# A change to a kernel

A Trainium2 kernel in raw Bass. Each change is traced through the code before it is run; then its result is given, and at the end why.

## The inputs

The reference program's inputs, by name, type and shape:

~~~text
x: float32 [8, 128, 512]
itok_B_0_23: int32 [8]
L0_cond_W: float32 [512, 512]
L0_cond_b: float32 [512]
L0_cond_lora_As: float32 [32, 512, 16]
L0_cond_lora_Bs: float32 [32, 16, 512]
L0_ffn_base_w: float32 [512, 512]
L0_ffn_base_b: float32 [512]
L0_ffn_A: float32 [64, 512]
L0_ffn_B: float32 [16, 512, 64]
L0_ffn_router_w: float32 [16, 512]
~~~

## The kernel

This version passes the check below. Parts that the changes do not touch are left out, as marked.

~~~python
from contextlib import ExitStack
import concourse.bass as bass
from concourse import mybir
F32 = mybir.dt.float32
F32R = mybir.dt.float32r
I32 = mybir.dt.int32
ALU = mybir.AluOpType
ACT = mybir.ActivationFunctionType
AX_X = mybir.AxisListType.X
P = 128
NT = 8
D = 512
KC = D // P
R = 16
RH = 64
E = 16
SMALL = RH + E
W2N = D + SMALL
MVN = R + W2N
MVA = MVN + R
W2H = W2N // 2
MVH = MVN // 2
BANK = 512
GN = E * RH
GC = GN // P
GH = GC // 2
SLOTS = 32
AL = 2 * KC * R
LORA_SCALE = 2.0
DELTA_SCALE = 0.5
TOPW_EPS = 1e-6
HR = 4 * R
HT = HR + 2
NB = 3
FOLDS = (2, 1, 0, 3)
W_LEFT, W_RIGHT = slice(0, D // 2), slice(D // 2, D)
W2_LEFT, W2_RIGHT = slice(D, D + W2H), slice(D + W2H, D + W2N)
WARM_UP = 13
ACT_TABLES = 2
def adaln_ffn_kernel(nc, x_t, x_n, w_cat, tables, slots, b1, b2, experts, out):
    with ExitStack() as ctx:
        def sb(name, shape, dt=F32):
            return ctx.enter_context(nc.sbuf_tensor(name, shape, dt))
        def bank(name, shape=(P, D)):
            return ctx.enter_context(nc.psum_tensor(name, list(shape), F32))
        def sem(name):
            return ctx.enter_context(nc.semaphore(name))
        xt_raw = sb("xt_raw", [P, NT, KC * P])
        xn = sb("xn", [P, NT, D])
        w_raw_all = sb("w_raw_all", [P, KC * (D + W2N)])
        w_raw = w_raw_all[:, :].rearrange("p (k n) -> p k n", k=KC)
# ... lines 52 to 59 left out
        w_hi = w_hi_all[:, :].rearrange("p (k n) -> p k n", k=KC)
        w_lo = w_lo_all[:, :].rearrange("p (k n) -> p k n", k=KC)
# ... lines 62 to 65 left out
        c_hi = sb("c_hi", [P, W2N], F32R)
        c_lo = sb("c_lo", [P, W2N], F32R)
        bias_part = sb("bias_part", [P, W2N])
        bp_hi = sb("bp_hi", [P, W2N], F32R)
        bp_lo = sb("bp_lo", [P, W2N], F32R)
        bias_hi = sb("bias_hi", [1, W2N], F32R)
        bias_lo = sb("bias_lo", [1, W2N], F32R)
        c_stack = sb("c_stack", [HT, NT, W2N], F32R)
        e_hi = sb("e_hi", [P, GC, D], F32R)
        e_lo = sb("e_lo", [P, GC, D], F32R)
        x_hi = sb("x_hi", [P, 2, KC, P], F32R)
        x_lo = sb("x_lo", [P, 2, KC, P], F32R)
        ident = sb("ident", [P, P])
        ones = sb("ones", [P, P], F32R)
        zeros = e_hi[:, 0, 0:2 * P]
        h_stack = sb("h_stack", [P, HT])
        ht = sb("ht", [HT, 2, P], F32R)
        routed = sb("routed", [P, 2, SMALL])
        neg_max = sb("neg_max", [P, 1])
        probs = sb("probs", [P, E + 8])
        prob_sum = sb("prob_sum", [P, 1])
# ... lines 87 to 95 left out
        gt_hi = w_hi_all[:, 0:2 * GC * P].rearrange("p (a j n) -> p a j n", a=2, j=GC)
        gt_lo = w_lo_all[:, 0:2 * GC * P].rearrange("p (a j n) -> p a j n", a=2, j=GC)
        spill = nc.dram_tensor("spill", (NT, 2, GC, P), F32, kind="Internal").ap()
        c_spill = nc.dram_tensor("c_spill", (NT, R, 4, W2N), F32, kind="Internal").ap()
        pairs = [bank(f"pair{n}", (P, 2 * BANK)) for n in range(4)]
        ps_c = pairs[1]
        ps_b = pairs[2]
        ps_z = pairs[0:2]
        ps_d = [pairs[2][:, 0:BANK], pairs[2][:, BANK:]]
        ps_warm = pairs[3][:, BANK:BANK + 2 * P]
        ps_ht = pairs[3][0:HT, 0:P]
        ps_rt = pairs[3][0:SMALL, P:2 * P]
        rest = pairs[3][:, BANK:BANK + E + 8]
        picked = pairs[3][:, BANK + 2 * E:BANK + 3 * E]
        ps_last = [ps_d[1][:, 0:D // 2], pairs[0][:, 0:D // 2]]
        def w2_cols(ps):
            return ps[:, BANK - W2H:BANK + W2H]
        a_cols = (slice(0, R), slice(MVN, MVA))
        z_lora = (BANK - MVH, BANK + MVH - R)
        z_small = (BANK - MVH + R, BANK - MVH)
# ... lines 116 to 127 left out
        in_xt = [sem("in_xt_first"), sem("in_xt_next"), sem("in_xt_rest")]
        in_exp = [sem(f"in_exp{q}") for q in range(4)]
        in_xn = [sem("in_xn_first"), sem("in_xn_next"), sem("in_xn_rest")]
        stacked = [sem(f"stacked{t}") for t in range(NT)]
        stacked_bias = sem("stacked_bias")
        c_spilled = sem("c_spilled")
        spilled = [sem(f"spilled{n}") for n in range(NB)]
        doubled = [sem(f"doubled{n}") for n in range(NB)]
        spread = [sem(f"spread{n}") for n in range(NB)]
# ... lines 137 to 139 left out
        wh_done = sem("wh_done")
        wl_first = sem("wl_first")
        wl_done = sem("wl_done")
# ... lines 143 to 145 left out
        ph_done = sem("ph_done")
        pl_done = sem("pl_done")
        pe_c = sem("pe_c")
        ch_done = sem("ch_done")
        cl_done = sem("cl_done")
        bias_step = sem("bias_step")
        bph_done = sem("bph_done")
        bpl_done = sem("bpl_done")
        pe_bias = sem("pe_bias")
        bh_done = sem("bh_done")
        bl_done = sem("bl_done")
        eh_done = sem("eh_done")
        el_pool_done = sem("el_pool_done")
        el_done = sem("el_done")
        warm = sem("warm")
        pe_warm = sem("pe_warm")
        consts = sem("consts")
        xh_done = sem("xh_done")
        lah_done = sem("lah_done")
        xl_early = sem("xl_early")
        x_done = sem("x_done")
        pe_first = sem("pe_first")
        pe_x = sem("pe_x")
        hh_done = sem("hh_done")
        hl_done = sem("hl_done")
        pe_ht = sem("pe_ht")
        ht_done = sem("ht_done")
        pe_z = sem("pe_z")
        small_done = sem("small_done")
        max_done = sem("max_done")
        exp_done = sem("exp_done")
# ... lines 177 to 195 left out
        def _(sp):
# ... lines 197 to 206 left out
            sp.dma_start(xt_raw[:, 0:2, :], x_t[:, 0:2, :]).then_inc(in_xt[0], 16)
            sp.wait_ge(in_slots, 16)
            for t in range(NT - ACT_TABLES):
                slot = sp.value_load(slot_row[0:1, t:t + 1], min_val=0, max_val=SLOTS - 1)
                src = tables[bass.ds(slot, 1), :, :].rearrange("o p n -> p (o n)")
                sp.dma_start(lora_raw[:, t, :], src).then_inc(in_lora, 16)
            for n, (part, done) in enumerate(((bias_hi, bh_done), (bias_lo, bl_done))):
                sp.wait_ge(done, 1)
                sp.dma_start(c_stack[HR + n:HR + n + 1, :, :].bitcast(F32),
                             part[0:1, :].unsqueeze(1).to_broadcast([1, NT, W2N]).bitcast(F32)
                             ).then_inc(stacked_bias, 16)
            for part, done, rows in ((c_hi, ch_done, 0), (c_lo, cl_done, 2)):
                sp.wait_ge(done, 1)
                for n in range(rows, rows + 2):
                    sp.dma_start(c_stack[n:HR:4, 0, :].bitcast(F32),
                                 part[0:R, :].bitcast(F32)).then_inc(stacked[0], 16)
            sp.wait_ge(c_spilled, 32)
            for t in range(1, NT):
                sp.dma_start(c_stack[0:HR, t, :].bitcast(F32),
                             c_spill[t].rearrange("r m n -> (r m) n")).then_inc(stacked[t], 16)
            def spread_routing(t):
                b = t % NB
                sp.wait_ge(wc_done, t + 1)
                sp.dma_start(spill[t].rearrange("a j n -> (a j) n"), weight_cols[:, b, :]).then_inc(spilled[b], 16)
                sp.wait_ge(rt_done, t + 1)
                sp.dma_start(hidden[RH:P, b, :], hidden[0:RH, b, :]).then_inc(doubled[b], 16)
                sp.wait_ge(spilled[b], 16 * (t // NB + 1))
                if t >= NB:
                    sp.wait_ge(g_done, 2 * (t - NB) + 2)
                for a in range(2):
                    sp.dma_start(weight_rows[a * RH:(a + 1) * RH, b, :, :],
                                 spill[t, a].partition_broadcast(RH)).then_inc(spread[b], 16)
            def store(t):
                sp.wait_ge(out_done, t + 1)
                sp.dma_start(out[t], xn[:, t, :]).then_inc(stored, 16)
            for t in range(NB):
                spread_routing(t)
            for t in range(NT - 1):
                if t >= 1:
# ... lines 246 to 255 left out
        def _(pool):
            pool.memset(ident[:, :], 0.0).then_inc(consts, 1)
            pool.wait_ge(consts, 1)
            pool.affine_select(out=ident[:, :], in_=ident[:, :], compare_op=ALU.not_equal, fill=1.0,
                               base=0, pattern=[[-1, P]], channel_multiplier=1).then_inc(consts, 1)
            pool.memset(ones[:, :].bitcast(F32), 1.0).then_inc(consts, 1)
            pool.memset(probs[:, E:E + 8], -1.0).then_inc(consts, 1)
            pool.memset(h_stack[:, HR:HT], 1.0).then_inc(consts, 1)
            def x_lo_part(t):
                par = t % 2
                pool.wait_ge(xh_done, t + 1)
                pool.tensor_tensor(x_lo[:, par].rearrange("p k n -> p (k n)"), xt_raw[:, t, :],
                                   x_hi[:, par].rearrange("p k n -> p (k n)").bitcast(F32),
                                   ALU.subtract).then_inc(x_done, 1)
            def lora_a_parts(t):
                cols = a_cols[t % 2]
                la = lora_raw[:, t, 0:KC * R].rearrange("p (k r) -> p k r", k=KC)
                pool.wait_ge(in_lora, 16 * NT)
                if t >= 2:
                    pool.wait_ge(pe_first, t - 1)
                pool.tensor_copy(p_hi[:, :, cols], la).then_inc(lah_done, 1)
                pool.wait_ge(lah_done, t + 1)
                pool.tensor_tensor(p_lo[:, :, cols], la, p_hi[:, :, cols].bitcast(F32),
                                   ALU.subtract).then_inc(x_done, 1)
            def split_experts_lo(q):
                js = slice(q * GC // 4, (q + 1) * GC // 4)
                pool.wait_ge(eh_done, q + 1)
                pool.tensor_tensor(e_lo[:, js, :], exp_raw[:, js, :], e_hi[:, js, :].bitcast(F32),
                                   ALU.subtract).then_inc(el_pool_done, 1)
            lora_a_parts(0)
            lora_a_parts(1)
            x_lo_part(2)
            lora_a_parts(2)
# ... lines 289 to 296 left out
        def _(act):
# ... lines 298 to 309 left out
            def x_hi_part(t):
                par = t % 2
                if t >= 2:
                    act.wait_ge(pe_x, t - 1)
                nc.scalar.activation(x_hi[:, par].rearrange("p k n -> p (k n)"), xt_raw[:, t, :],
                                     ACT.Copy).then_inc(xh_done, 1)
            def split_experts(q):
                js = slice(q * GC // 4, (q + 1) * GC // 4)
                act.wait_ge(in_exp[q], 16)
                nc.scalar.activation(e_hi[:, js, :], exp_raw[:, js, :], ACT.Copy).then_inc(eh_done, 1)
            def folded_hi(n):
                act.wait_ge(pe_p, n + 1)
                nc.scalar.activation(p_hi[:, FOLDS[n], R:MVN], w2_cols(pairs[FOLDS[n]]),
                                     ACT.Copy).then_inc(ph_done, 1)
            def load_experts(q):
                js = slice(q * GC // 4, (q + 1) * GC // 4)
                act.dma_start(exp_raw[:, js, :], experts[:, js, :]).then_inc(in_exp[q], 16)
            act.wait_ge(in_xt[0], 16)
            x_hi_part(0)
            x_hi_part(1)
            load_experts(0)
            load_experts(1)
            act.dma_start(xt_raw[:, 2:4, :], x_t[:, 2:4, :]).then_inc(in_xt[1], 16)
            load_experts(2)
            act.dma_start(xn[:, 0:2, :], x_n[:, 0:2, :]).then_inc(in_xn[0], 16)
            load_experts(3)
            act.wait_ge(bias_step, KC + 1)
            nc.scalar.activation(bp_hi[:, :], bias_part[:, :], ACT.Copy).then_inc(bph_done, 1)
            folded_hi(0)
            act.wait_ge(in_lora, 16 * NT)
            nc.scalar.activation(lb_hi[:, :, :].rearrange("p k (t r) -> p t k r", t=NT),
                                 lora_raw[:, :, KC * R:AL].rearrange("p t (k r) -> p t k r", k=KC),
                                 ACT.Copy).then_inc(lbh_done, 1)
            for n in range(1, KC):
                folded_hi(n)
            act.wait_ge(pe_bias, 1)
            nc.scalar.activation(bias_hi[:, :], w2_cols(ps_b)[0:1, :], ACT.Copy).then_inc(bh_done, 1)
            act.wait_ge(pe_warm, 1)
            split_experts(0)
            split_experts(1)
            act.wait_ge(pe_c, 1)
            nc.scalar.activation(c_hi[:, :], w2_cols(ps_c), ACT.Copy).then_inc(ch_done, 1)
            for n, (part, done) in enumerate(((c_hi, ch_done), (c_lo, cl_done))):
                act.wait_ge(done, 1)
                act.dma_start(c_spill[:, :, 2 * n:2 * n + 2, :].rearrange("t r a n -> (t r) a n"),
                              part[:, :].unsqueeze(1).to_broadcast([P, 2, W2N]).bitcast(F32)
                              ).then_inc(c_spilled, 16)
            h_parts = h_stack[:, 0:HR].rearrange("p (r a b) -> p a b r", a=2, b=2)
            def lora_hi(t):
                z = z_lora[t % 2]
                act.wait_ge(pe_first, t + 1)
                if t >= 1:
                    act.wait_ge(pe_ht, t)
                src = ps_z[t % 2][:, z:z + R].unsqueeze(1).to_broadcast([P, 2, R])
                nc.scalar.activation(h_parts[:, :, 0, :].bitcast(F32R), src, ACT.Copy, scale=LORA_SCALE).then_inc(hh_done, 1)
            def lora_t(t):
                act.wait_ge(pe_ht, t + 1)
                if t >= 2:
                    act.wait_ge(pe_z, t - 1)
                else:
                    act.wait_ge(consts, 5)
                nc.scalar.activation(ht[:, t % 2, :], ps_ht, ACT.Copy).then_inc(ht_done, 1)
            def exps(t):
                act.wait_ge(small_done, t + 1)
                act.wait_ge(max_done, t + 1)
                if t >= 1:
                    act.wait_ge(picked_done, t)
                    act.wait_ge(den0_done, t)
                else:
                    act.wait_ge(consts, 5)
                nc.scalar.activation(probs[:, 0:E], routed[:, t % 2, RH:SMALL], ACT.Exp,
                                     bias=neg_max[:, 0:1],
                                     accum_out=prob_sum[:, 0:1]).then_inc(exp_done, 1)
            def routing_rows(t):
                b = t % NB
                act.wait_ge(pe_rt, t + 1)
                if t >= NB:
                    act.wait_ge(spilled[b], 16 * (t // NB))
                    act.wait_ge(g_done, 2 * (t - NB) + 2)
                nc.scalar.activation(weight_cols[:, b, :], ps_rt[RH:SMALL, :], ACT.Copy).then_inc(wc_done, 1)
                nc.scalar.activation(hidden[0:RH, b, :], ps_rt[0:RH, :], ACT.Copy).then_inc(rt_done, 1)
            def g_hi(t, half):
                js = slice(half * GH, (half + 1) * GH)
                act.wait_ge(g_done, 2 * t + half + 1)
                if t >= 2:
                    act.wait_ge(pe_d, t - 1)
                nc.scalar.activation(gt_hi[:, t % 2, js, :], g[:, js, :], ACT.Copy).then_inc(gh_done, 1)
            lora_hi(0)
            split_experts(2)
            act.wait_ge(in_xt[1], 16)
            lora_t(0)
            act.dma_start(xt_raw[:, 4:NT, :], x_t[:, 4:NT, :]).then_inc(in_xt[2], 16)
            act.dma_start(xn[:, 2:4, :], x_n[:, 2:4, :]).then_inc(in_xn[1], 16)
            x_hi_part(2)
            lora_hi(1)
            exps(0)
            lora_t(1)
            split_experts(3)
            x_hi_part(3)
            lora_hi(2)
            routing_rows(0)
            exps(1)
            act.wait_ge(in_xt[2], 16)
            lora_t(2)
            x_hi_part(4)
            lora_hi(3)
            routing_rows(1)
            exps(2)
            lora_t(3)
            g_hi(0, 0)
            g_hi(0, 1)
            act.dma_start(xn[:, 4:NT, :], x_n[:, 4:NT, :]).then_inc(in_xn[2], 16)
            lora_hi(4)
            routing_rows(2)
            exps(3)
# ... lines 425 to 437 left out
        @block.vector
        def _(dve):
            nc.vector.memset(zeros.bitcast(F32), 0.0).then_inc(warm, 1)
            dve.wait_ge(in_w2_left, 16)
            nc.vector.tensor_copy(w_hi[:, 0, W2_LEFT], w_raw[:, 0, W2_LEFT]).then_inc(wh_first, 1)
            dve.wait_ge(in_w2_right, 16)
            nc.vector.tensor_copy(w_hi[:, 0, W2_RIGHT], w_raw[:, 0, W2_RIGHT]).then_inc(wh_first, 1)
            dve.wait_ge(wh_first, 2)
            nc.vector.tensor_tensor(w_lo[:, 0, D:], w_raw[:, 0, D:], w_hi[:, 0, D:].bitcast(F32),
                                    ALU.subtract).then_inc(wl_first, 1)
            dve.wait_ge(wh_left, 1)
            dve.wait_ge(wh_done, 1)
            nc.vector.tensor_tensor(w_lo[:, 0, 0:D], w_raw[:, 0, 0:D], w_hi[:, 0, 0:D].bitcast(F32),
                                    ALU.subtract).then_inc(wl_done, 1)
            def bias_part_of(k):
                if k == 0:
                    dve.wait_ge(in_b, 32)
                    nc.vector.tensor_scalar(bias_part[:, :], w_raw[:, 0, D:], b1_col[:, 0:1], None,
                                            ALU.mult).then_inc(bias_step, 1)
                    dve.wait_ge(bias_step, 1)
                    nc.vector.tensor_tensor(bias_part[0:1, SMALL:], bias_part[0:1, SMALL:], b2_row[0:1, :],
                                            ALU.add).then_inc(bias_step, 1)
                else:
                    dve.wait_ge(bias_step, k + 1)
                    nc.vector.scalar_tensor_tensor(out=bias_part[:, :], in0=w_raw[:, k, D:],
                                                   scalar=b1_col[:, k:k + 1], in1=bias_part[:, :],
                                                   op0=ALU.mult, op1=ALU.add).then_inc(bias_step, 1)
            for k in range(1, KC):
                dve.wait_ge(wh_done, k + 1)
                nc.vector.tensor_tensor(w_lo[:, k, :], w_raw[:, k, :], w_hi[:, k, :].bitcast(F32),
                                        ALU.subtract).then_inc(wl_done, 1)
            for k in range(KC):
                bias_part_of(k)
            def folded_lo(n):
                dve.wait_ge(ph_done, n + 1)
                m = FOLDS[n]
                nc.vector.tensor_tensor(p_lo[:, m, R:MVN], w2_cols(pairs[m]),
                                        p_hi[:, m, R:MVN].bitcast(F32), ALU.subtract).then_inc(pl_done, 1)
            def split_experts_lo(q):
                js = slice(q * GC // 4, (q + 1) * GC // 4)
                dve.wait_ge(eh_done, q + 1)
                nc.vector.tensor_tensor(e_lo[:, js, :], exp_raw[:, js, :], e_hi[:, js, :].bitcast(F32),
                                        ALU.subtract).then_inc(el_done, 1)
            folded_lo(0)
            dve.wait_ge(bph_done, 1)
            nc.vector.tensor_tensor(bp_lo[:, :], bias_part[:, :], bp_hi[:, :].bitcast(F32),
                                    ALU.subtract).then_inc(bpl_done, 1)
            folded_lo(1)
            dve.wait_ge(lbh_done, 1)
            nc.vector.tensor_tensor(lb_lo[:, :, :].rearrange("p k (t r) -> p t k r", t=NT),
                                    lora_raw[:, :, KC * R:AL].rearrange("p t (k r) -> p t k r", k=KC),
                                    lb_hi[:, :, :].rearrange("p k (t r) -> p t k r", t=NT).bitcast(F32),
                                    ALU.subtract).then_inc(lbl_done, 1)
            for n in range(2, KC):
                folded_lo(n)
            for t in range(2):
                dve.wait_ge(xh_done, t + 1)
                nc.vector.tensor_tensor(x_lo[:, t].rearrange("p k n -> p (k n)"), xt_raw[:, t, :],
                                        x_hi[:, t].rearrange("p k n -> p (k n)").bitcast(F32),
                                        ALU.subtract).then_inc(xl_early, 1)
            dve.wait_ge(bh_done, 1)
            nc.vector.tensor_tensor(bias_lo[:, :], w2_cols(ps_b)[0:1, :], bias_hi[:, :].bitcast(F32),
                                    ALU.subtract).then_inc(bl_done, 1)
            dve.wait_ge(ch_done, 1)
            nc.vector.tensor_tensor(c_lo[:, :], w2_cols(ps_c), c_hi[:, :].bitcast(F32),
                                    ALU.subtract).then_inc(cl_done, 1)
            h_parts = h_stack[:, 0:HR].rearrange("p (r a b) -> p a b r", a=2, b=2)
            def lora_lo(t):
                z = z_lora[t % 2]
                dve.wait_ge(hh_done, t + 1)
                nc.vector.scalar_tensor_tensor(
                    out=h_parts[:, :, 1, :].bitcast(F32R),
                    in0=ps_z[t % 2][:, z:z + R].unsqueeze(1).to_broadcast([P, 2, R]),
                    scalar=LORA_SCALE, in1=h_parts[:, :, 0, :],
                    op0=ALU.mult, op1=ALU.subtract).then_inc(hl_done, 1)
            def read_z(t):
                par = t % 2
                dve.wait_ge(pe_z, t + 1)
                if t >= 2:
                    dve.wait_ge(pe_rt, t - 1)
                if t >= 1:
                    dve.wait_ge(exp_done, t)
                nc.vector.tensor_copy(routed[:, par, :],
                                      ps_z[par][:, z_small[par]:z_base[par]]).then_inc(small_done, 1)
                dve.wait_ge(small_done, t + 1)
                nc.vector.tensor_reduce(neg_max[:, :], routed[:, par, RH:SMALL], AX_X, ALU.max,
                                        negate=True).then_inc(max_done, 1)
                dve.wait_ge(in_xn[min(t // 2, 2)], 16)
                nc.vector.tensor_tensor(xn[:, t, :], ps_z[par][:, z_base[par]:z_base[par] + D], xn[:, t, :],
                                        ALU.add).then_inc(acc_done, 1)
            def route(t):
                dve.wait_ge(consts, 5)
                dve.wait_ge(exp_done, t + 1)
                nc.vector.max(top8[:, :], probs[:, :]).then_inc(top_done, 1)
                dve.wait_ge(top_done, t + 1)
# ... lines 533 to 550 left out
            def weigh(t, half):
                b = t % NB
                js = slice(half * GH, (half + 1) * GH)
                if half == 0:
                    dve.wait_ge(doubled[b], 16 * (t // NB + 1))
                    dve.wait_ge(spread[b], 32 * (t // NB + 1))
                    if t == 0:
                        dve.wait_ge(el_done, 2)
                        dve.wait_ge(el_pool_done, 2)
                if t >= 1:
                    dve.wait_ge(gh_done, 2 * (t - 1) + half + 1)
                    dve.wait_ge(gl_done, 2 * (t - 1) + half + 1)
                nc.vector.tensor_tensor(g[:, js, :], weight_rows[:, b, js, :],
                                        hidden[:, b, :].unsqueeze(1).to_broadcast([P, GH, P]),
                                        ALU.mult).then_inc(g_done, 1)
# ... lines 566 to 571 left out
            def finish(t):
                dve.wait_ge(pe_d, t + 1)
                dve.wait_ge(acc_done, t + 1)
                nc.vector.tensor_tensor(xn[:, t, :], ps_d[t % 2], xn[:, t, :], ALU.add).then_inc(out_done, 1)
            split_experts_lo(0)
            lora_lo(0)
            split_experts_lo(1)
            read_z(0)
            lora_lo(1)
            route(0)
            read_z(1)
            lora_lo(2)
            route(1)
            read_z(2)
            lora_lo(3)
            route(2)
            weigh(0, 0)
            weigh(0, 1)
# ... lines 590 to 614 left out
        def _(pe):
            def mm(out_ap, lhs, rhs, first, last):
                return nc.tensor.matmul(out_ap, lhs, rhs, start=first, stop=last)
            def halves(pair, lo_col, border, lhs, rhs, first, last):
                mm(pair[:, lo_col:BANK], lhs, rhs[:, 0:border], first, last)
                n = rhs.shape[-1] - border
                return mm(pair[:, BANK:BANK + n], lhs, rhs[:, border:], first, last)
# ... lines 622 to 654 left out
            def fold_last(m):
                fold_pass(m, KC - 1, w_hi, w_hi, False, False)
                fold_pass(m, KC - 1, w_hi, w_lo, False, False)
                fold_pass(m, KC - 1, w_lo, w_hi, False, True).then_inc(pe_p, 1)
            pe.wait_ge(wh_done, KC)
            pe.wait_ge(wl_done, KC)
            for m in FOLDS:
                fold_last(m)
            pe.wait_ge(consts, 5)
            pe.wait_ge(bph_done, 1)
            pe.wait_ge(bpl_done, 1)
            pe.wait_ge(pl_done, 1)
            halves(ps_b, BANK - W2H, W2H, ones[:, :], bp_hi[:, :], True, False)
            halves(ps_b, BANK - W2H, W2H, ones[:, :], bp_lo[:, :], False, True).then_inc(pe_bias, 1)
            pe.wait_ge(lbh_done, 1)
            pe.wait_ge(lbl_done, 1)
            pe.wait_ge(pl_done, 2)
            for k in range(KC):
                for n, (lhs, rhs) in enumerate(((lb_hi, w_hi), (lb_hi, w_lo), (lb_lo, w_hi))):
                    last = halves(ps_c, BANK - W2H, W2H, lhs[:, k, :], rhs[:, k, D:],
                                  k == 0 and n == 0, k == KC - 1 and n == 2)
            last.then_inc(pe_c, 1)
            def x_first(t):
                if t < 2:
                    pe.wait_ge(xl_early, t + 1)
                    pe.wait_ge(x_done, t + 1)
                else:
                    pe.wait_ge(x_done, 2 * t)
                if t >= 2:
                    pe.wait_ge(acc_done, t - 1)
                elif t == 1:
                    pe.wait_ge(cl_done, 1)
                out_cols, cols = first_half[t % 2]
                x_side(t, out_cols, cols).then_inc(pe_first, 1)
            def x_other(t):
                out_cols, cols = other_half[t % 2]
                x_side(t, out_cols, cols).then_inc(pe_x, 1)
            def x_side(t, out_cols, cols):
                par = t % 2
                for k in range(KC):
                    if t == 0 and k == 0:
                        pe.wait_ge(pl_done, KC)
                    for n, (lhs, rhs) in enumerate(((x_hi, p_hi), (x_hi, p_lo), (x_lo, p_hi))):
                        last = mm(ps_z[par][:, out_cols], lhs[:, par, k, :], rhs[:, k, cols],
                                  k == 0 and n == 0, k == KC - 1 and n == 2)
                return last
            def lora_transpose(t):
                pe.wait_ge(hh_done, t + 1)
                pe.wait_ge(hl_done, t + 1)
                if t == 0:
                    pe.wait_ge(pl_done, KC)
                else:
                    pe.wait_ge(ht_done, t)
                if t >= 2:
                    pe.wait_ge(rt_done, t - 1)
                nc.tensor.transpose(ps_ht, h_stack[:, :], ident[:, :]).then_inc(pe_ht, 1)
            def lora_product(t):
                par = t % 2
                pe.wait_ge(ht_done, t + 1)
                pe.wait_ge(stacked[t], 64 if t == 0 else 16)
                if t == 0:
                    pe.wait_ge(stacked_bias, 32)
                border = BANK - z_small[par]
                nc.tensor.matmul(ps_z[par][:, z_small[par]:BANK], ht[:, par, :], c_stack[:, t, 0:border],
                                 start=False, stop=True, skip_group_check=True)
                nc.tensor.matmul(ps_z[par][:, BANK:BANK + W2N - border], ht[:, par, :], c_stack[:, t, border:],
                                 start=False, stop=True, skip_group_check=True).then_inc(pe_z, 1)
            def routing_transpose(t):
                pe.wait_ge(weights_done, t + 1)
                if t >= 1:
                    pe.wait_ge(rt_done, t)
                pe.wait_ge(ht_done, min(t + 2, NT))
                nc.tensor.transpose(ps_rt, routed[:, t % 2, :], ident[:, :]).then_inc(pe_rt, 1)
# ... lines 728 to 757 left out
                experts_part(7)
            x_first(0)
            x_other(0)
            lora_transpose(0)
            x_first(1)
            lora_product(0)
            x_other(1)
            lora_transpose(1)
            x_first(2)
            lora_product(1)
            routing_transpose(0)
            x_other(2)
            lora_transpose(2)
            x_first(3)
# ... lines 772 to 778 left out
            pe.wait_ge(eh_done, 4)
            pe.wait_ge(el_done, 2)
            pe.wait_ge(el_pool_done, 2)
            pe.wait_ge(bl_done, 1)
            for t in range(NT - 1):
                iteration(t)
            pe.wait_ge(acc_done, NT - 1)
# ... lines 786 to 788 left out
def kernel(x, itok_B_0_23, L0_cond_W, L0_cond_b, L0_cond_lora_As, L0_cond_lora_Bs, L0_ffn_base_w,
# ... lines 790 to 795 left out
    x_t = c(x.reshape(NT, P, KC, P).transpose(3, 0, 2, 1).reshape(P, NT, KC * P))
    x_n = c(x.transpose(1, 0, 2))
# ... lines 798 to 811 left out
    aps = [nc.dram_tensor(n, v.shape, mybir.dt.from_np(v.dtype), kind="ExternalInput").ap()
           for n, v in arrays.items()]
    out = nc.dram_tensor("out", (NT, P, D), F32, kind="ExternalOutput").ap()
# ... lines 815 to 818 left out
~~~

## The check

Each version is built for the chip and then run in the instruction-level simulator with its race detector on. The run must end, and the outputs must be finite and agree with the reference within bounds. A version can fail by a data race, a semaphore race, a deadlock, NaN or inf, wrong values, a read of memory that it has not written, or a refusal by the build. The simulator fills memory that was never written with NaN and refuses most reads of bytes that still belong to an earlier tile.

## Change 1, to the kernel above

~~~diff
--- before.py
+++ after.py
@@ -32,7 +32,7 @@
 HR = 4 * R
 HT = HR + 2
 NB = 3
-FOLDS = (2, 1, 0, 3)
+FOLDS = (1, 0, 2, 3)
 W_LEFT, W_RIGHT = slice(0, D // 2), slice(D // 2, D)
 W2_LEFT, W2_RIGHT = slice(D, D + W2H), slice(D + W2H, D + W2N)
 WARM_UP = 13
@@ -68,8 +68,8 @@
         bias_part = sb("bias_part", [P, W2N])
         bp_hi = sb("bp_hi", [P, W2N], F32R)
         bp_lo = sb("bp_lo", [P, W2N], F32R)
-        bias_hi = sb("bias_hi", [1, W2N], F32R)
-        bias_lo = sb("bias_lo", [1, W2N], F32R)
+        bias_hi = sb("bias_hi", [HT, W2N], F32R)
+        low_row = sb("low_row", [HT, 1])
         c_stack = sb("c_stack", [HT, NT, W2N], F32R)
         e_hi = sb("e_hi", [P, GC, D], F32R)
         e_lo = sb("e_lo", [P, GC, D], F32R)
@@ -80,6 +80,9 @@
         zeros = e_hi[:, 0, 0:2 * P]
         h_stack = sb("h_stack", [P, HT])
         ht = sb("ht", [HT, 2, P], F32R)
+        h_first = sb("h_first", [P, P])
+        ht_first_hi = sb("ht_first_hi", [P, P], F32R)
+        ht_first_lo = sb("ht_first_lo", [P, P], F32R)
         routed = sb("routed", [P, 2, SMALL])
         neg_max = sb("neg_max", [P, 1])
         probs = sb("probs", [P, E + 8])
@@ -96,7 +99,6 @@
         gt_hi = w_hi_all[:, 0:2 * GC * P].rearrange("p (a j n) -> p a j n", a=2, j=GC)
         gt_lo = w_lo_all[:, 0:2 * GC * P].rearrange("p (a j n) -> p a j n", a=2, j=GC)
         spill = nc.dram_tensor("spill", (NT, 2, GC, P), F32, kind="Internal").ap()
-        c_spill = nc.dram_tensor("c_spill", (NT, R, 4, W2N), F32, kind="Internal").ap()
         pairs = [bank(f"pair{n}", (P, 2 * BANK)) for n in range(4)]
         ps_c = pairs[1]
         ps_b = pairs[2]
@@ -104,6 +106,7 @@
         ps_d = [pairs[2][:, 0:BANK], pairs[2][:, BANK:]]
         ps_warm = pairs[3][:, BANK:BANK + 2 * P]
         ps_ht = pairs[3][0:HT, 0:P]
+        ps_ht_first = pairs[3][:, 0:P]
         ps_rt = pairs[3][0:SMALL, P:2 * P]
         rest = pairs[3][:, BANK:BANK + E + 8]
         picked = pairs[3][:, BANK + 2 * E:BANK + 3 * E]
@@ -130,7 +133,6 @@
         in_xn = [sem("in_xn_first"), sem("in_xn_next"), sem("in_xn_rest")]
         stacked = [sem(f"stacked{t}") for t in range(NT)]
         stacked_bias = sem("stacked_bias")
-        c_spilled = sem("c_spilled")
         spilled = [sem(f"spilled{n}") for n in range(NB)]
         doubled = [sem(f"doubled{n}") for n in range(NB)]
         spread = [sem(f"spread{n}") for n in range(NB)]
@@ -153,13 +155,14 @@
         bpl_done = sem("bpl_done")
         pe_bias = sem("pe_bias")
         bh_done = sem("bh_done")
-        bl_done = sem("bl_done")
+        bias_rows = sem("bias_rows")
         eh_done = sem("eh_done")
         el_pool_done = sem("el_pool_done")
         el_done = sem("el_done")
         warm = sem("warm")
         pe_warm = sem("pe_warm")
         consts = sem("consts")
+        low_row_set = sem("low_row_set")
         xh_done = sem("xh_done")
         lah_done = sem("lah_done")
         xl_early = sem("xl_early")
@@ -170,6 +173,7 @@
         hl_done = sem("hl_done")
         pe_ht = sem("pe_ht")
         ht_done = sem("ht_done")
+        ht_first_done = sem("ht_first_done")
         pe_z = sem("pe_z")
         small_done = sem("small_done")
         max_done = sem("max_done")
@@ -210,20 +214,20 @@
                 slot = sp.value_load(slot_row[0:1, t:t + 1], min_val=0, max_val=SLOTS - 1)
                 src = tables[bass.ds(slot, 1), :, :].rearrange("o p n -> p (o n)")
                 sp.dma_start(lora_raw[:, t, :], src).then_inc(in_lora, 16)
-            for n, (part, done) in enumerate(((bias_hi, bh_done), (bias_lo, bl_done))):
-                sp.wait_ge(done, 1)
-                sp.dma_start(c_stack[HR + n:HR + n + 1, :, :].bitcast(F32),
-                             part[0:1, :].unsqueeze(1).to_broadcast([1, NT, W2N]).bitcast(F32)
-                             ).then_inc(stacked_bias, 16)
-            for part, done, rows in ((c_hi, ch_done, 0), (c_lo, cl_done, 2)):
-                sp.wait_ge(done, 1)
-                for n in range(rows, rows + 2):
-                    sp.dma_start(c_stack[n:HR:4, 0, :].bitcast(F32),
-                                 part[0:R, :].bitcast(F32)).then_inc(stacked[0], 16)
-            sp.wait_ge(c_spilled, 32)
-            for t in range(1, NT):
-                sp.dma_start(c_stack[0:HR, t, :].bitcast(F32),
-                             c_spill[t].rearrange("r m n -> (r m) n")).then_inc(stacked[t], 16)
+            def stack_rows(t):
+                for part, done, row in ((c_hi, ch_done, 0), (c_lo, cl_done, 2 * R)):
+                    sp.wait_ge(done, 1)
+                    sp.dma_start(c_stack[row:row + 2 * R, t, :].bitcast(F32),
+                                 part[R * t:R * t + R, :].unsqueeze(1).to_broadcast([R, 2, W2N]).bitcast(F32)
+                                 ).then_inc(stacked[t], 16)
+            for t in range(1, 5):
+                stack_rows(t)
+            sp.wait_ge(bias_rows, 1)
+            sp.dma_start(c_stack[HR:HT, 2:NT, :].bitcast(F32),
+                         c_stack[HR:HT, 1:2, :].to_broadcast([2, NT - 2, W2N]).bitcast(F32)
+                         ).then_inc(stacked_bias, 16)
+            for t in range(5, NT):
+                stack_rows(t)
             def spread_routing(t):
                 b = t % NB
                 sp.wait_ge(wc_done, t + 1)
@@ -239,7 +243,9 @@
             def store(t):
                 sp.wait_ge(out_done, t + 1)
                 sp.dma_start(out[t], xn[:, t, :]).then_inc(stored, 16)
-            for t in range(NB):
+            spread_routing(0)
+            sp.dma_start(xn[:, 4:NT, :], x_n[:, 4:NT, :]).then_inc(in_xn[2], 16)
+            for t in range(1, NB):
                 spread_routing(t)
             for t in range(NT - 1):
                 if t >= 1:
@@ -261,6 +267,7 @@
             pool.memset(ones[:, :].bitcast(F32), 1.0).then_inc(consts, 1)
             pool.memset(probs[:, E:E + 8], -1.0).then_inc(consts, 1)
             pool.memset(h_stack[:, HR:HT], 1.0).then_inc(consts, 1)
+            pool.memset(h_first[:, :], 0.0).then_inc(consts, 1)
             def x_lo_part(t):
                 par = t % 2
                 pool.wait_ge(xh_done, t + 1)
@@ -282,6 +289,7 @@
                 pool.wait_ge(eh_done, q + 1)
                 pool.tensor_tensor(e_lo[:, js, :], exp_raw[:, js, :], e_hi[:, js, :].bitcast(F32),
                                    ALU.subtract).then_inc(el_pool_done, 1)
+            pool.wait_ge(ph_done, 1)
             lora_a_parts(0)
             lora_a_parts(1)
             x_lo_part(2)
@@ -324,50 +332,51 @@
             def load_experts(q):
                 js = slice(q * GC // 4, (q + 1) * GC // 4)
                 act.dma_start(exp_raw[:, js, :], experts[:, js, :]).then_inc(in_exp[q], 16)
+            load_experts(0)
+            load_experts(1)
             act.wait_ge(in_xt[0], 16)
             x_hi_part(0)
             x_hi_part(1)
-            load_experts(0)
-            load_experts(1)
             act.dma_start(xt_raw[:, 2:4, :], x_t[:, 2:4, :]).then_inc(in_xt[1], 16)
             load_experts(2)
-            act.dma_start(xn[:, 0:2, :], x_n[:, 0:2, :]).then_inc(in_xn[0], 16)
-            load_experts(3)
-            act.wait_ge(bias_step, KC + 1)
-            nc.scalar.activation(bp_hi[:, :], bias_part[:, :], ACT.Copy).then_inc(bph_done, 1)
-            folded_hi(0)
             act.wait_ge(in_lora, 16 * NT)
             nc.scalar.activation(lb_hi[:, :, :].rearrange("p k (t r) -> p t k r", t=NT),
                                  lora_raw[:, :, KC * R:AL].rearrange("p t (k r) -> p t k r", k=KC),
                                  ACT.Copy).then_inc(lbh_done, 1)
-            for n in range(1, KC):
+            act.dma_start(xn[:, 0:2, :], x_n[:, 0:2, :]).then_inc(in_xn[0], 16)
+            load_experts(3)
+            act.dma_start(xt_raw[:, 4:NT, :], x_t[:, 4:NT, :]).then_inc(in_xt[2], 16)
+            act.dma_start(xn[:, 2:4, :], x_n[:, 2:4, :]).then_inc(in_xn[1], 16)
+            for n in range(KC):
                 folded_hi(n)
-            act.wait_ge(pe_bias, 1)
-            nc.scalar.activation(bias_hi[:, :], w2_cols(ps_b)[0:1, :], ACT.Copy).then_inc(bh_done, 1)
             act.wait_ge(pe_warm, 1)
             split_experts(0)
             split_experts(1)
+            act.wait_ge(bias_step, KC + 1)
+            nc.scalar.activation(bp_hi[:, :], bias_part[:, :], ACT.Copy).then_inc(bph_done, 1)
             act.wait_ge(pe_c, 1)
             nc.scalar.activation(c_hi[:, :], w2_cols(ps_c), ACT.Copy).then_inc(ch_done, 1)
-            for n, (part, done) in enumerate(((c_hi, ch_done), (c_lo, cl_done))):
-                act.wait_ge(done, 1)
-                act.dma_start(c_spill[:, :, 2 * n:2 * n + 2, :].rearrange("t r a n -> (t r) a n"),
-                              part[:, :].unsqueeze(1).to_broadcast([P, 2, W2N]).bitcast(F32)
-                              ).then_inc(c_spilled, 16)
-            h_parts = h_stack[:, 0:HR].rearrange("p (r a b) -> p a b r", a=2, b=2)
+            def lora_first():
+                z = z_lora[0]
+                act.wait_ge(pe_first, 1)
+                act.wait_ge(consts, 6)
+                nc.scalar.activation(h_first[:, 0:R], ps_z[0][:, z:z + R], ACT.Copy,
+                                     scale=LORA_SCALE).then_inc(hh_done, 1)
+            def lora_first_t():
+                act.wait_ge(pe_ht, 1)
+                nc.scalar.activation(ht_first_hi[:, :], ps_ht_first, ACT.Copy).then_inc(ht_done, 1)
+            h_parts = h_stack[:, 0:HR].rearrange("p (a r b) -> p a b r", a=2, b=2)
             def lora_hi(t):
                 z = z_lora[t % 2]
                 act.wait_ge(pe_first, t + 1)
-                if t >= 1:
+                if t >= 2:
                     act.wait_ge(pe_ht, t)
                 src = ps_z[t % 2][:, z:z + R].unsqueeze(1).to_broadcast([P, 2, R])
                 nc.scalar.activation(h_parts[:, :, 0, :].bitcast(F32R), src, ACT.Copy, scale=LORA_SCALE).then_inc(hh_done, 1)
             def lora_t(t):
                 act.wait_ge(pe_ht, t + 1)
-                if t >= 2:
+                if t >= 3:
                     act.wait_ge(pe_z, t - 1)
-                else:
-                    act.wait_ge(consts, 5)
                 nc.scalar.activation(ht[:, t % 2, :], ps_ht, ACT.Copy).then_inc(ht_done, 1)
             def exps(t):
                 act.wait_ge(small_done, t + 1)
@@ -376,7 +385,7 @@
                     act.wait_ge(picked_done, t)
                     act.wait_ge(den0_done, t)
                 else:
-                    act.wait_ge(consts, 5)
+                    act.wait_ge(consts, 6)
                 nc.scalar.activation(probs[:, 0:E], routed[:, t % 2, RH:SMALL], ACT.Exp,
                                      bias=neg_max[:, 0:1],
                                      accum_out=prob_sum[:, 0:1]).then_inc(exp_done, 1)
@@ -394,23 +403,23 @@
                 if t >= 2:
                     act.wait_ge(pe_d, t - 1)
                 nc.scalar.activation(gt_hi[:, t % 2, js, :], g[:, js, :], ACT.Copy).then_inc(gh_done, 1)
-            lora_hi(0)
+            lora_first()
             split_experts(2)
+            lora_first_t()
             act.wait_ge(in_xt[1], 16)
-            lora_t(0)
-            act.dma_start(xt_raw[:, 4:NT, :], x_t[:, 4:NT, :]).then_inc(in_xt[2], 16)
-            act.dma_start(xn[:, 2:4, :], x_n[:, 2:4, :]).then_inc(in_xn[1], 16)
             x_hi_part(2)
+            act.wait_ge(pe_bias, 1)
+            nc.scalar.activation(bias_hi[HR:HT, :], w2_cols(ps_b)[HR:HT, :], ACT.Copy).then_inc(bh_done, 1)
             lora_hi(1)
             exps(0)
             lora_t(1)
+            x_hi_part(3)
             split_experts(3)
-            x_hi_part(3)
             lora_hi(2)
             routing_rows(0)
             exps(1)
+            lora_t(2)
             act.wait_ge(in_xt[2], 16)
-            lora_t(2)
             x_hi_part(4)
             lora_hi(3)
             routing_rows(1)
@@ -418,7 +427,6 @@
             lora_t(3)
             g_hi(0, 0)
             g_hi(0, 1)
-            act.dma_start(xn[:, 4:NT, :], x_n[:, 4:NT, :]).then_inc(in_xn[2], 16)
             lora_hi(4)
             routing_rows(2)
             exps(3)
@@ -438,6 +446,9 @@
         @block.vector
         def _(dve):
             nc.vector.memset(zeros.bitcast(F32), 0.0).then_inc(warm, 1)
+            nc.vector.memset(low_row[HR:HT, :], -1.0).then_inc(low_row_set, 1)
+            dve.wait_ge(low_row_set, 1)
+            nc.vector.memset(low_row[HR:HR + 1, :], 0.0).then_inc(low_row_set, 1)
             dve.wait_ge(in_w2_left, 16)
             nc.vector.tensor_copy(w_hi[:, 0, W2_LEFT], w_raw[:, 0, W2_LEFT]).then_inc(wh_first, 1)
             dve.wait_ge(in_w2_right, 16)
@@ -449,6 +460,15 @@
             dve.wait_ge(wh_done, 1)
             nc.vector.tensor_tensor(w_lo[:, 0, 0:D], w_raw[:, 0, 0:D], w_hi[:, 0, 0:D].bitcast(F32),
                                     ALU.subtract).then_inc(wl_done, 1)
+            for k in range(1, KC):
+                dve.wait_ge(wh_done, k + 1)
+                nc.vector.tensor_tensor(w_lo[:, k, :], w_raw[:, k, :], w_hi[:, k, :].bitcast(F32),
+                                        ALU.subtract).then_inc(wl_done, 1)
+            def x_lo_early(t):
+                dve.wait_ge(xh_done, t + 1)
+                nc.vector.tensor_tensor(x_lo[:, t].rearrange("p k n -> p (k n)"), xt_raw[:, t, :],
+                                        x_hi[:, t].rearrange("p k n -> p (k n)").bitcast(F32),
+                                        ALU.subtract).then_inc(xl_early, 1)
             def bias_part_of(k):
                 if k == 0:
                     dve.wait_ge(in_b, 32)
@@ -462,12 +482,6 @@
                     nc.vector.scalar_tensor_tensor(out=bias_part[:, :], in0=w_raw[:, k, D:],
                                                    scalar=b1_col[:, k:k + 1], in1=bias_part[:, :],
                                                    op0=ALU.mult, op1=ALU.add).then_inc(bias_step, 1)
-            for k in range(1, KC):
-                dve.wait_ge(wh_done, k + 1)
-                nc.vector.tensor_tensor(w_lo[:, k, :], w_raw[:, k, :], w_hi[:, k, :].bitcast(F32),
-                                        ALU.subtract).then_inc(wl_done, 1)
-            for k in range(KC):
-                bias_part_of(k)
             def folded_lo(n):
                 dve.wait_ge(ph_done, n + 1)
                 m = FOLDS[n]
@@ -478,30 +492,38 @@
                 dve.wait_ge(eh_done, q + 1)
                 nc.vector.tensor_tensor(e_lo[:, js, :], exp_raw[:, js, :], e_hi[:, js, :].bitcast(F32),
                                         ALU.subtract).then_inc(el_done, 1)
-            folded_lo(0)
-            dve.wait_ge(bph_done, 1)
-            nc.vector.tensor_tensor(bp_lo[:, :], bias_part[:, :], bp_hi[:, :].bitcast(F32),
-                                    ALU.subtract).then_inc(bpl_done, 1)
-            folded_lo(1)
+            x_lo_early(0)
+            x_lo_early(1)
             dve.wait_ge(lbh_done, 1)
             nc.vector.tensor_tensor(lb_lo[:, :, :].rearrange("p k (t r) -> p t k r", t=NT),
                                     lora_raw[:, :, KC * R:AL].rearrange("p t (k r) -> p t k r", k=KC),
                                     lb_hi[:, :, :].rearrange("p k (t r) -> p t k r", t=NT).bitcast(F32),
                                     ALU.subtract).then_inc(lbl_done, 1)
-            for n in range(2, KC):
-                folded_lo(n)
-            for t in range(2):
-                dve.wait_ge(xh_done, t + 1)
-                nc.vector.tensor_tensor(x_lo[:, t].rearrange("p k n -> p (k n)"), xt_raw[:, t, :],
-                                        x_hi[:, t].rearrange("p k n -> p (k n)").bitcast(F32),
-                                        ALU.subtract).then_inc(xl_early, 1)
-            dve.wait_ge(bh_done, 1)
-            nc.vector.tensor_tensor(bias_lo[:, :], w2_cols(ps_b)[0:1, :], bias_hi[:, :].bitcast(F32),
-                                    ALU.subtract).then_inc(bl_done, 1)
+            bias_part_of(0)
+            bias_part_of(1)
+            folded_lo(0)
+            folded_lo(1)
+            bias_part_of(2)
+            folded_lo(2)
+            folded_lo(3)
+            bias_part_of(3)
+            dve.wait_ge(bph_done, 1)
+            nc.vector.tensor_tensor(bp_lo[:, :], bias_part[:, :], bp_hi[:, :].bitcast(F32),
+                                    ALU.subtract).then_inc(bpl_done, 1)
             dve.wait_ge(ch_done, 1)
             nc.vector.tensor_tensor(c_lo[:, :], w2_cols(ps_c), c_hi[:, :].bitcast(F32),
                                     ALU.subtract).then_inc(cl_done, 1)
-            h_parts = h_stack[:, 0:HR].rearrange("p (r a b) -> p a b r", a=2, b=2)
+            def lora_first_lo():
+                dve.wait_ge(ht_done, 1)
+                nc.vector.tensor_tensor(ht_first_lo[:, :], ps_ht_first, ht_first_hi[:, :].bitcast(F32),
+                                        ALU.subtract).then_inc(ht_first_done, 1)
+            def stack_bias():
+                dve.wait_ge(bh_done, 1)
+                dve.wait_ge(low_row_set, 2)
+                nc.vector.scalar_tensor_tensor(out=c_stack[HR:HT, 1, :], in0=bias_hi[HR:HT, :].bitcast(F32),
+                                               scalar=low_row[HR:HT, 0:1], in1=w2_cols(ps_b)[HR:HT, :],
+                                               op0=ALU.mult, op1=ALU.add).then_inc(bias_rows, 1)
+            h_parts = h_stack[:, 0:HR].rearrange("p (a r b) -> p a b r", a=2, b=2)
             def lora_lo(t):
                 z = z_lora[t % 2]
                 dve.wait_ge(hh_done, t + 1)
@@ -526,7 +548,7 @@
                 nc.vector.tensor_tensor(xn[:, t, :], ps_z[par][:, z_base[par]:z_base[par] + D], xn[:, t, :],
                                         ALU.add).then_inc(acc_done, 1)
             def route(t):
-                dve.wait_ge(consts, 5)
+                dve.wait_ge(consts, 6)
                 dve.wait_ge(exp_done, t + 1)
                 nc.vector.max(top8[:, :], probs[:, :]).then_inc(top_done, 1)
                 dve.wait_ge(top_done, t + 1)
@@ -574,16 +596,17 @@
                 dve.wait_ge(acc_done, t + 1)
                 nc.vector.tensor_tensor(xn[:, t, :], ps_d[t % 2], xn[:, t, :], ALU.add).then_inc(out_done, 1)
             split_experts_lo(0)
-            lora_lo(0)
+            lora_first_lo()
+            stack_bias()
+            lora_lo(1)
+            read_z(0)
+            route(0)
             split_experts_lo(1)
-            read_z(0)
-            lora_lo(1)
-            route(0)
+            lora_lo(2)
             read_z(1)
-            lora_lo(2)
             route(1)
+            lora_lo(3)
             read_z(2)
-            lora_lo(3)
             route(2)
             weigh(0, 0)
             weigh(0, 1)
@@ -660,15 +683,9 @@
             pe.wait_ge(wl_done, KC)
             for m in FOLDS:
                 fold_last(m)
-            pe.wait_ge(consts, 5)
-            pe.wait_ge(bph_done, 1)
-            pe.wait_ge(bpl_done, 1)
-            pe.wait_ge(pl_done, 1)
-            halves(ps_b, BANK - W2H, W2H, ones[:, :], bp_hi[:, :], True, False)
-            halves(ps_b, BANK - W2H, W2H, ones[:, :], bp_lo[:, :], False, True).then_inc(pe_bias, 1)
             pe.wait_ge(lbh_done, 1)
             pe.wait_ge(lbl_done, 1)
-            pe.wait_ge(pl_done, 2)
+            pe.wait_ge(pl_done, 1)
             for k in range(KC):
                 for n, (lhs, rhs) in enumerate(((lb_hi, w_hi), (lb_hi, w_lo), (lb_lo, w_hi))):
                     last = halves(ps_c, BANK - W2H, W2H, lhs[:, k, :], rhs[:, k, D:],
@@ -698,22 +715,49 @@
                         last = mm(ps_z[par][:, out_cols], lhs[:, par, k, :], rhs[:, k, cols],
                                   k == 0 and n == 0, k == KC - 1 and n == 2)
                 return last
+            def bias():
+                pe.wait_ge(consts, 6)
+                pe.wait_ge(bph_done, 1)
+                pe.wait_ge(bpl_done, 1)
+                halves(ps_b, BANK - W2H, W2H, ones[:, :], bp_hi[:, :], True, False)
+                halves(ps_b, BANK - W2H, W2H, ones[:, :], bp_lo[:, :], False, True).then_inc(pe_bias, 1)
+            def lora_first_transpose():
+                pe.wait_ge(hh_done, 1)
+                pe.wait_ge(consts, 6)
+                nc.tensor.transpose(ps_ht_first, h_first[:, :], ident[:, :]).then_inc(pe_ht, 1)
+            def lora_first_product():
+                border = BANK - z_small[0]
+                def part(lhs, rhs, last):
+                    nc.tensor.matmul(ps_z[0][:, z_small[0]:BANK], lhs, rhs[:, 0:border],
+                                     start=False, stop=last, skip_group_check=True)
+                    return nc.tensor.matmul(ps_z[0][:, BANK:BANK + W2N - border], lhs, rhs[:, border:],
+                                            start=False, stop=last, skip_group_check=True)
+                pe.wait_ge(ht_done, 1)
+                pe.wait_ge(ch_done, 1)
+                part(ht_first_hi[:, :], c_hi, False)
+                pe.wait_ge(cl_done, 1)
+                part(ht_first_hi[:, :], c_lo, False)
+                pe.wait_ge(ht_first_done, 1)
+                part(ht_first_lo[:, :], c_hi, False)
+                pe.wait_ge(bias_rows, 1)
+                part(ones[HR:HT, :], c_stack[HR:HT, 1, :], True).then_inc(pe_z, 1)
             def lora_transpose(t):
                 pe.wait_ge(hh_done, t + 1)
-                pe.wait_ge(hl_done, t + 1)
-                if t == 0:
-                    pe.wait_ge(pl_done, KC)
-                else:
-                    pe.wait_ge(ht_done, t)
+                pe.wait_ge(hl_done, t)
+                pe.wait_ge(ht_done, t)
+                if t == 1:
+                    pe.wait_ge(ht_first_done, 1)
                 if t >= 2:
                     pe.wait_ge(rt_done, t - 1)
                 nc.tensor.transpose(ps_ht, h_stack[:, :], ident[:, :]).then_inc(pe_ht, 1)
             def lora_product(t):
                 par = t % 2
                 pe.wait_ge(ht_done, t + 1)
-                pe.wait_ge(stacked[t], 64 if t == 0 else 16)
-                if t == 0:
-                    pe.wait_ge(stacked_bias, 32)
+                pe.wait_ge(stacked[t], 32)
+                if t == 1:
+                    pe.wait_ge(bias_rows, 1)
+                else:
+                    pe.wait_ge(stacked_bias, 16)
                 border = BANK - z_small[par]
                 nc.tensor.matmul(ps_z[par][:, z_small[par]:BANK], ht[:, par, :], c_stack[:, t, 0:border],
                                  start=False, stop=True, skip_group_check=True)
@@ -758,14 +802,15 @@
                 experts_part(7)
             x_first(0)
             x_other(0)
-            lora_transpose(0)
+            lora_first_transpose()
+            bias()
             x_first(1)
-            lora_product(0)
+            lora_first_product()
             x_other(1)
             lora_transpose(1)
             x_first(2)
+            routing_transpose(0)
             lora_product(1)
-            routing_transpose(0)
             x_other(2)
             lora_transpose(2)
             x_first(3)
@@ -779,7 +824,6 @@
             pe.wait_ge(eh_done, 4)
             pe.wait_ge(el_done, 2)
             pe.wait_ge(el_pool_done, 2)
-            pe.wait_ge(bl_done, 1)
             for t in range(NT - 1):
                 iteration(t)
             pe.wait_ge(acc_done, NT - 1)
~~~

### Trace

1. The hunks, in order.
- `FOLDS` becomes (1, 0, 2, 3): order of PSUM `pairs`, meaning of `pe_p`, `ph_done`, `pl_done`.
- `bias_hi` gets HT=66 partitions; `bias_lo`, `c_spill`, `c_spilled`, `bl_done` go; `low_row`, `h_first`, `ht_first_hi/lo`, `ps_ht_first` (pair 3, cols 0:128), `bias_rows`, `low_row_set`, `ht_first_done` come.
- SP: `stack_rows(t)` fills `c_stack[0:64, t]`; a broadcast fills rows 64:66; the `xn[:, 4:NT]` load moves here.
- Pool: a memset that makes the sixth `consts` increment; a wait on `ph_done`.
- ACT: loads reordered; `lora_first`, `lora_first_t`; `h_parts` as `(a r b)`; waits relaxed in `lora_hi`, `lora_t`.
- DVE: `low_row` memsets, reordered prologue, `lora_first_lo`, `stack_bias`; `lora_lo(0)` gone.
- PE: `bias()` moved, tile-0 transpose and product, new counts, `routing_transpose(0)` earlier, `bl_done` wait gone.

`experts_product`, `fold_pass`, `g_lo`, `iteration`, `kernel`, `route` and some allocations are partly left out.

2. PSUM reuse after folding. Is a pair overwritten before it is read? `ps_c` is pair 1 = `FOLDS[0]`; `pe.wait_ge(pl_done, 1)` follows `folded_lo(0)`, itself behind `ph_done` 1. `x_side` waits `pl_done` KC at t=0, k=0, ahead of the writes to pair 0, pair 3 (`lora_first_transpose`) and pair 2 (`bias()`). `x_first(1)` waits `cl_done` before pair 1. Pair 2 later serves as `ps_d`; the lost `bl_done` wait is replaced by `pe.wait_ge(bias_rows, 1)`, raised by the last reader, `stack_bias`, which waited `bh_done`.

3. Prologue waits. Is there a cycle? ACT: `folded_hi(0..3)`, then `bias_step` 5, then `pe_c`. DVE gives `bias_step` 2 (k=0), 3, 4, 5, the last after `folded_lo(3)`, which needs only `ph_done` 4. `pe_c` needs `lbh_done`, `lbl_done`, `pl_done` 1, all raised earlier. Pool's `ph_done` 1 depends on `pe_p`, not on `x_done`. Every wait has an earlier producer.

4. Row layout. `(a r b)` gives column 32a+2r+b, b=0 high, b=1 low. `stack_rows` sends `c_hi[16t+r]` twice to rows 2r, 2r+1 and `c_lo[16t+r]` to rows 32+2r, 33+2r. The four products hi·hi, lo·hi, hi·lo, lo·lo line up. At t=7 the source is partitions 112:128, in range. Two DMAs per `stacked[t]`, wait 32: the full count. The destination is [32, 592], the source [16, 2, 592]: equal counts, partitions stepped only in dim 0 on both sides, repetition only on the source, which the Trainium skill, DMA: Bandwidth & Descriptors, allows. Whether the builder accepts differently split shapes is not printed; it stays a possible refusal.

5. Tile 0. `h_first` is zeroed by Pool (`consts` 6); `lora_first` waits `consts` 6 and `pe_first` 1, and writes columns 0:16 from column z=512−304=208 of pair 0. The transpose waits `hh_done` 1. `ht_first_hi` is written behind `pe_ht` 1, `ht_first_lo` behind `ht_done` 1, so ACT and DVE do not meet in that bank. Rows 16:128 of the transpose are zero, so the K=128 product picks `c_hi[0:16]`; all 128 rows of `c_hi`, `c_lo` are written, behind `ch_done`, `cl_done`. Output columns 224:512 and 512:816 end at 208+608=816, the span of MVN; `start=False` adds to what `x_first(0)` and `x_other(0)` wrote. The write to bank 0 follows `lora_first`'s read through `ht_done` 1.

6. Bias rows. `low_row` ends as 0 on partition 64 and −1 on 65, the second memset behind `low_row_set` 1, the read behind 2. `ones` is 128×128, so every partition of `ps_b` holds the same sum. Row 64 = 0·hi + sum, rounded on write; row 65 = sum − hi. All operands start at partition 64, one tensor input is PSUM. `bias_hi[64:66]` is written before `bh_done`. The broadcast to t=2..7 waits `bias_rows`, touches partitions 64:66 only, and PE waits `stacked_bias` 16 for t≥2. `c_stack[:, 0]` is never written and `lora_product(0)` is no longer called.

7. The K=2 matmul `part(ones[HR:HT, :], c_stack[HR:HT, 1, :], True)`. Both operands start at 64, a legal row position. Does it collide with the matmuls before it in pair 0? The Trainium skill, PSUM — Partial Sum Buffer, names collisions between row tiles of one tiling mode, and says matmuls start and complete in program order. The predecessors use all 128 rows; the two K=2 matmuls share one row tile and go to different banks; the successor `x_other(1)` writes pair 1. No pair of distinct row tiles of one tiling mode shares a bank.

8. Counts in the loop. `hl_done` now reaches t after `lora_lo(t)`, matching `pe.wait_ge(hl_done, t)`. `pe_ht`: 1 first transpose, t+1 after `lora_transpose(t)`. `lora_hi(1)` is the first write of `h_stack[:, 0:64]`; `lora_hi(2)` waits `pe_ht` 2, its reader; `lora_hi(7)` waits 7. `ht` slot 1 is first written at t=1, slot 0 at t=2; t=3 waits `pe_z` 2 = `lora_product(1)`, t=7 waits 6 = `lora_product(5)`. `lora_transpose(1)` overwrites `ps_ht_first` behind `ht_done` 1 and `ht_first_done` 1. The dropped `consts` wait in `lora_t` is covered by the earlier one in `lora_first`.

9. Reordered steady state. PE `lora_first_product` needs `bias_rows`; ACT raises `bh_done` after `x_hi_part(2)` (`pe_x` 1) and `pe_bias`, both earlier on PE. `lora_lo(1)` needs `hh_done` 2, from `pe_first` 2, also earlier. `read_z(0)` then gets `pe_z` 1 and raises `acc_done` 1 for `x_first(2)`. `routing_transpose(0)` needs `weights_done` 1 and `ht_done` 2; `route(0)` needs `exps(0)`, and `lora_t(1)` follows it with `pe_ht` 2 already raised. `lora_lo(2)` needs `lora_hi(2)`, behind `x_hi_part(3)` (`pe_x` 2) and `pe_first` 3, none of which needs `read_z(1)`. `lora_lo(3)` needs `x_first(3)` (`acc_done` 2, from `read_z(1)` before it) and ACT's `lora_t(2)`, which needs `hl_done` 2 and `rt_done` 1. The chain unwinds without a loop. `lora_lo(2)` reads bank 0 of pair 0 after `read_z(0)` and before `lora_product(2)`, held by `ht_done` 3.

10. Moved loads and space. `xt_raw[:, 4:NT]` and `xn[:, 2:4]` are first writes of their own tensors, read behind `in_xt[2]` and `in_xn[1]`. SP issues `xn[:, 4:NT]` after `spread_routing(0)`; `read_z(4)` waits `in_xn[2]` 16. SBUF gains 3×512 bytes and `low_row`, and loses 2368.

11. Weighing. No printed line shows a race, a cycle, an unwritten read or a wrong value. What remains possible is a refusal by the build, first of the [32, 592] against [16, 2, 592] DMA, then of the float32r matmul at partition 64; neither follows from a printed rule. The riskiest new access is `lora_transpose(1)` overwriting `ps_ht_first` while DVE may read it, closed by `pe.wait_ge(ht_first_done, 1)`. The version is expected to pass.

Verdict before the run: it passes the check (chance of passing: 64 in 100).

### Result

The version passed the check. It also gave the right result on a Trainium2 chip.

## Why change 1 passed

A near version failed with a data race:

~~~text
RaceCondition: Serialization hazard (Pool instruction with Q7 core 4 writing SBUF partitions 64-79 then Pool instruction with Q7 core 0 writing SBUF partitions 64-79): the earlier instruction is Pool instruction #11 and engine Pool is only synchronized with Pool instructions through #5 when the current instruction issues; two Q7 cores both reading, or both writing, the same 16 SBUF partitions at the same time can corrupt data and hang the Pool engine (seen on trn2 hardware). Make the Pool engine wait for the earlier instruction's completion before it issues the current one.
Earlier instruction:
[cut]
~~~

From that version to this one (the hunks that bear on the fault; 5 others are left out):

~~~diff
--- before.py
+++ after.py
@@ -163,4 +163,5 @@
         pe_warm = sem("pe_warm")
         consts = sem("consts")
+        low_row_set = sem("low_row_set")
         xh_done = sem("xh_done")
         lah_done = sem("lah_done")
@@ -268,7 +269,4 @@
             pool.memset(h_stack[:, HR:HT], 1.0).then_inc(consts, 1)
             pool.memset(h_first[:, :], 0.0).then_inc(consts, 1)
-            pool.memset(low_row[HR:HT, :], -1.0).then_inc(consts, 1)
-            pool.wait_ge(consts, 7)
-            pool.memset(low_row[HR:HR + 1, :], 0.0).then_inc(consts, 1)
             def x_lo_part(t):
                 par = t % 2
@@ -449,4 +447,7 @@
         def _(dve):
             nc.vector.memset(zeros.bitcast(F32), 0.0).then_inc(warm, 1)
+            nc.vector.memset(low_row[HR:HT, :], -1.0).then_inc(low_row_set, 1)
+            dve.wait_ge(low_row_set, 1)
+            nc.vector.memset(low_row[HR:HR + 1, :], 0.0).then_inc(low_row_set, 1)
             dve.wait_ge(in_w2_left, 16)
             nc.vector.tensor_copy(w_hi[:, 0, W2_LEFT], w_raw[:, 0, W2_LEFT]).then_inc(wh_first, 1)
@@ -519,5 +520,5 @@
             def stack_bias():
                 dve.wait_ge(bh_done, 1)
-                dve.wait_ge(consts, 8)
+                dve.wait_ge(low_row_set, 2)
                 nc.vector.scalar_tensor_tensor(out=c_stack[HR:HT, 1, :], in0=bias_hi[HR:HT, :].bitcast(F32),
                                                scalar=low_row[HR:HT, 0:1], in1=w2_cols(ps_b)[HR:HT, :],
~~~

The delicate place is `low_row`, the new constant on partitions 64:66. The rule comes from the near version's message: two Q7 cores must not write the same 16 SBUF partitions unless Pool waits between the instructions, whatever tensors they write. Cores count from the operand's start partition.

The near version issued `pool.memset(low_row[HR:HT, :], -1.0)` on Pool. It starts at partition 64, so core 0 writes 64-79. The full-height memsets before it start at 0, so core 4 writes 64-79. Instruction #11 is likely `pool.memset(h_first[:, :], 0.0)`, directly before it. The only printed wait ahead of that pair is `pool.wait_ge(consts, 1)`, which covers the `ident` memset alone, likely the "#5" of the message; `pool.wait_ge(consts, 7)` came after it. The Trainium skill, GPSIMD Engine Reference, states that consecutive Pool instructions are no barrier between cores. The hazard is real on trn2.

This version writes `low_row` on the Vector engine. `dve.wait_ge(low_row_set, 1)` orders the two overlapping memsets, and `dve.wait_ge(low_row_set, 2)` orders the read in `stack_bias`. The Pool memsets that remain behind `pool.wait_ge(consts, 1)`, `h_first` included, still follow each other without waits, but all start at partition 0, so each group of 16 partitions keeps one core.

The trace in hindsight. Steps 2, 5, 6, 8 and 9 carried the forecast. Step 6 closed the `low_row` ordering, but no step tested the new `h_first` memset against its Pool neighbours or asked why `low_row` sits on the Vector engine; step 11 ranked the `ps_ht_first` overwrite riskiest. The result settles the two build doubts, the [32, 592] against [16, 2, 592] DMA and the float32r matmul at partition 64; step 6's "rounded on write" rests on no printed rule, and a pass within bounds shows only that the bias rows are accurate enough. Resting on left-out lines: step 5 (columns of `first_half`, `other_half`), step 8 (calls at t=7), step 9 (`weights_done` in `route`), step 10 (`read_z(4)`, allocations).

To carry over. When a change adds a Pool compute instruction, compare its start partition with those of the Pool instructions still in flight before it. A different start that reaches the same 16 partitions, both reading or both writing them, needs a wait on their completion or an explicit drain, even on another tensor.
